# A change to a kernel

A Trainium2 kernel in Tile. Each change is traced through the code before it is run; then its result is given, and at the end why.

## The inputs

From the reference program:

~~~python
kernel_name = 'mk_adj_seq_d1_adj_256_870abe'
def setup_inputs(seed: int = 0):
    np.random.seed(seed)
    _w = jnp.asarray
    def _rec_inputs():
        import jax
        import jax.numpy as jnp
        _gk = jax.random.key(seed)
        x = -9.806e-05 + 1 * jax.random.normal(jax.random.fold_in(_gk, 1), (16, 1024, 256), jnp.float32)
        _a = jax.random.bernoulli(jax.random.fold_in(_gk, 2), 0.00390625, (1024, 1024))
        _a = jnp.logical_or(_a, jnp.swapaxes(_a, -1, -2))
        _a = jnp.logical_or(_a, jnp.eye(1024, dtype=bool))
        _af = _a.astype(jnp.float32)
        _af = _af * jax.random.uniform(jax.random.fold_in(_gk, 3), (1024, 1024), jnp.float32, 0.05, 0.189921)
        adj = _af
        return x, adj
    x, adj = _rec_inputs()
    def _L0_gnn_setup():
        import jax, jax.numpy as jnp
        import numpy as np
        B, C, D = (16, 128, 256)
        key = jax.random.key(seed)
        ks = jax.random.split(key, 12)
        s = 0.05
        return {'h_t': jax.random.normal(ks[0], (B, C, D), jnp.float32), 'A_a': jax.random.normal(ks[1], (C, C), jnp.float32) * s, 'A_m': jax.random.normal(ks[2], (C, C), jnp.float32) * s, 'W1': jax.random.normal(ks[3], (2 * D, D), jnp.float32) * s, 'b1': jax.random.normal(ks[4], (D,), jnp.float32) * s, 'W2': jax.random.normal(ks[5], (D, 1), jnp.float32) * s, 'b2': jax.random.normal(ks[6], (1,), jnp.float32) * s, 'Wa': jax.random.normal(ks[7], (D, D), jnp.float32) * s, 'ba': jax.random.normal(ks[8], (D,), jnp.float32) * s, 'Wm': jax.random.normal(ks[9], (D, D), jnp.float32) * s, 'bm': jax.random.normal(ks[10], (D,), jnp.float32) * s, 'beta1': jnp.float32(1.0), 'beta2': jnp.float32(1.0), 'beta3': jnp.float32(1.0)}
    _L0_gnn_all = _L0_gnn_setup()
    _L0_gnn_in = {k: v for k, v in _L0_gnn_all.items() if k in ('W1', 'b1', 'W2', 'b2', 'Wa', 'ba', 'Wm', 'bm', 'beta1', 'beta2', 'beta3', )}
    del _L0_gnn_all
    return {
        "x": x,
        "adj": adj,
        "L0_gnn_W1": _L0_gnn_in["W1"],
        "L0_gnn_b1": _L0_gnn_in["b1"],
        "L0_gnn_W2": _L0_gnn_in["W2"],
        "L0_gnn_b2": _L0_gnn_in["b2"],
        "L0_gnn_Wa": _L0_gnn_in["Wa"],
        "L0_gnn_ba": _L0_gnn_in["ba"],
        "L0_gnn_Wm": _L0_gnn_in["Wm"],
        "L0_gnn_bm": _L0_gnn_in["bm"],
        "L0_gnn_beta1": _L0_gnn_in["beta1"],
        "L0_gnn_beta2": _L0_gnn_in["beta2"],
        "L0_gnn_beta3": _L0_gnn_in["beta3"],
    }
~~~

## The kernel

This version passes the check below.

~~~python
from contextlib import ExitStack
import concourse.bass as bass
import concourse.tile as tile
from concourse import bass_isa, mybir
from concourse._compat import with_exitstack
FP = mybir.dt.float32
FR = mybir.dt.float32r
I32 = mybir.dt.int32
AF = mybir.ActivationFunctionType
ALU = mybir.AluOpType
AX = mybir.AxisListType
P = 128
@with_exitstack
def kernel_body(
    ctx: ExitStack,
    tc: tile.TileContext,
    x: bass.AP,
    xT: bass.AP,
    adj: bass.AP,
    adjT: bass.AP,
    W1: bass.AP,
    b1: bass.AP,
    W2: bass.AP,
    b2: bass.AP,
    Wa: bass.AP,
    ba: bass.AP,
    Wm: bass.AP,
    bm: bass.AP,
    beta1: bass.AP,
    beta2: bass.AP,
    beta3: bass.AP,
    out: bass.AP,
):
    nc = tc.nc
    B, N, D = x.shape
    NT = N // P
    DC = D // P
    GB = 4
    NG = B // GB
    GD = GB * D
    W = 64
    NW = P // W
    TW = 5
    E = TW * P
    S = 24
    V = 32
    HALVES = [[0], [0], [0, 1], [1], [1]]
    OFF = [0, V, 2 * V, 4 * V, 5 * V, 6 * V]
    RC = 5 + S
    BIG = float(N * N)
    assert D == 256 and DC == 2 and NW == 2 and S % 8 == 0
    const = ctx.enter_context(tc.tile_pool(name="const", bufs=1))
    dram = ctx.enter_context(tc.tile_pool(name="dram", bufs=1, space=bass.MemoryType.DRAM))
    table = [dram.tile([N, 2 * GD], FP, name=f"table{g}") for g in range(NG)]
    adj_flat = adjT.rearrange("v (u one) -> (v u) one", one=1)
    x_rows = x.rearrange("b n d -> n b d")
    xT_rows = xT.rearrange("b (c p) n -> p (b c) n", p=P)
    def load_rows(src, n, name):
        t = const.tile([P, n], FP, name=name)
        nc.scalar.dma_start(t, bass.AP(tensor=src.tensor, offset=src.offset, ap=[[0, P], [1, n]]))
        return t
    def load_weights(src, name):
        t = const.tile([P, DC, D], FP, name=name)
        nc.scalar.dma_start(t, src.rearrange("(c p) k -> p c k", p=P))
        return t
    w_u = load_weights(W1[0:D], "w_u")
    w_v = load_weights(W1[D:2 * D], "w_v")
    b1_b = load_rows(b1, D, "b1_b")
    w2_b = load_rows(W2, D, "w2_b")
    b2_b = load_rows(b2, 1, "b2_b")
    def fixed(shape, name, dt=FP):
        return const.tile(shape, dt, name=name)
    ones = fixed([P, 2], "ones")
    nc.vector.memset(ones[:, 0:1], 1.0)
    nc.vector.memset(ones[:, 1:2], -1.0)
    ukey = fixed([P, N], "ukey")
    nc.vector.tensor_tensor_scan(ukey, ones[:, 0:1].to_broadcast([P, N]), ones[:, 1:2].to_broadcast([P, N]),
                                 float(N + 1), ALU.mult, ALU.add)
    upto = fixed([P, E], "upto")
    nc.vector.tensor_scalar(upto, ukey[:, :E], -1.0, float(N), ALU.mult, ALU.add)
    rows32 = fixed([P, 32], "rows32")
    nc.vector.transpose(rows32, upto[:, :32])
    row = rows32[:, 0:1]
    for q in range(1, P // 32):
        sl = slice(32 * q, 32 * q + 32)
        nc.vector.tensor_scalar(row[sl], row[sl], float(32 * q), None, ALU.add)
    late = fixed([P, 1], "late")
    nc.vector.tensor_scalar(late, row, float(W), None, ALU.is_ge)
    soon = fixed([P, 1], "soon")
    nc.vector.tensor_scalar(soon, row, float(W), None, ALU.is_lt)
    inw = fixed([P, 1], "inw")
    nc.vector.scalar_tensor_tensor(inw, late, -float(W), row, ALU.mult, ALU.add)
    upper = fixed([P, 1], "upper")
    nc.vector.tensor_scalar(upper, inw, float(V), None, ALU.is_ge)
    lower = fixed([P, 1], "lower")
    nc.vector.tensor_scalar(lower, inw, float(V), None, ALU.is_lt)
    MID = TW // 2
    until = fixed([P, 1], "until")
    nc.vector.tensor_scalar(until, upper, float((TW - 1 - MID) * P), float((MID + 1) * P), ALU.mult, ALU.add)
    since = fixed([P, 1], "since")
    nc.vector.tensor_scalar(since, upper, float(MID * P), None, ALU.mult)
    base = fixed([P, 1], "base")
    nc.vector.tensor_scalar(base, upper, float(E), None, ALU.mult)
    ahead = fixed([P, P], "ahead")
    below = fixed([P, P], "below")
    hv = fixed([P, 2 * NW, 1], "hv")
    for q in range(2 * NW):
        nc.vector.tensor_tensor(hv[:, q, :], late if q // 2 else soon, upper if q % 2 else lower, ALU.mult)
    nc.vector.memset(below, 0.0)
    for q in range(2 * NW):
        c = slice(q * V, (q + 1) * V)
        nc.vector.tensor_scalar(ahead[:, c], upto[:, c], row, hv[:, q, :], ALU.is_le if q % 2 else ALU.is_gt, ALU.mult)
        if q % 2:
            nc.vector.tensor_scalar(ahead[:, c], ahead[:, c], -1.0, None, ALU.mult)
            nc.vector.tensor_copy(below[:, c], hv[:, q - 1, :].to_broadcast([P, V]))
    slot_of = fixed([P, NW, TW], "slot_of")
    for w in range(NW):
        nc.vector.tensor_scalar(slot_of[:, w, :], upto[:, :TW], float(P), row, ALU.mult, ALU.add)
    swap = fixed([P, P], "swap", FR)
    for w in range(NW):
        nc.vector.tensor_scalar(swap[:, w * W:(w + 1) * W], upto[:, (1 - w) * W:(2 - w) * W], row, None, ALU.is_equal)
    ident = fixed([P, P], "ident")
    nc.vector.tensor_scalar(ident, upto[:, :P], row, None, ALU.is_equal)
    place = fixed([P, 2, V], "place")
    nc.vector.tensor_copy(place.rearrange("p k v -> p (k v)"), upto[:, :W])
    slot, nth = upto, upto[:, :S]
    unit = fixed([P, P], "unit", FR)
    nc.vector.tensor_scalar(unit, upto[:, :P], 0.0, None, ALU.is_ge)
    edge = fixed([P, 1], "edge")
    nc.vector.tensor_scalar(edge, inw, 0.0, None, ALU.is_equal)
    def spread(parts, v):
        nc.vector.tensor_copy(parts, v)
        nc.vector.tensor_tensor(parts[W:], v[W:], parts[W:].bitcast(FP), ALU.subtract)
        nc.vector.tensor_scalar(parts, parts.bitcast(FP), edge, None, ALU.mult)
    b1_p = fixed([P, D], "b1_p", FR)
    spread(b1_p, b1_b)
    bias_p = fixed([P, D], "bias_p", FR)
    uidx = const.tile([P, NT * NW, TW], I32, name="uidx")
    vidx = const.tile([P, NT * NW, TW], I32, name="vidx")
    val = const.tile([P, NT * NW, TW], FP, name="val")
    onehot = const.tile([P, NT * NW, OFF[TW]], mybir.dt.bfloat16, name="onehot")
    whose = const.tile([P, NT * NW, E], mybir.dt.uint8, name="whose")
    thr = const.tile([P, NT], FP, name="thr")
    rest = const.tile([P, NT], FP, name="rest")
    nc.gpsimd.memset(val, 0.0)
    turns = const.tile([P, NT + 1], I32, name="turns")
    main = ctx.enter_context(ExitStack())
    gat = main.enter_context(tc.tile_pool(name="gat", bufs=1))
    one = main.enter_context(tc.tile_pool(name="one", bufs=1))
    big = main.enter_context(tc.tile_pool(name="big", bufs=2))
    hts = main.enter_context(tc.tile_pool(name="hts", bufs=NT + 2))
    wk = main.enter_context(tc.tile_pool(name="wk", bufs=3))
    psc = main.enter_context(tc.tile_pool(name="psc", bufs=2, space=bass.MemoryType.PSUM))
    psa = main.enter_context(tc.tile_pool(name="psa", bufs=1, space=bass.MemoryType.PSUM))
    psm = main.enter_context(tc.tile_pool(name="psm", bufs=2, space=bass.MemoryType.PSUM))
    def small(name):
        return psm.tile([P, 512], FP, name="misc")
    def aside(vt):
        return psc.tile([P, GD], FP, name="pc") if vt < EARLY else small("pl")
    def lists(vt):
        key = big.tile([P, N], FP, name="key", bufs=2)
        nc.sync.dma_start(key, adjT[vt * P:(vt + 1) * P, :])
        yield
        R = wk.tile([P, RC], FP, name="R", bufs=2)
        top = R[:, 5:5 + S]
        count = wk.tile([P, 1], FP, name="count", bufs=2)
        unread = one.tile([P, N], mybir.dt.uint8, name="unread")
        nc.vector.scalar_tensor_tensor(key, key, 0.0, ukey, ALU.not_equal, ALU.mult)
        nc.scalar.activation(unread, key, AF.Sign, accum_out=count)
        for s in range(0, S, 8):
            yield
            nc.vector.max(top[:, s:s + 8], key)
            if s + 8 < S:
                nc.vector.scalar_tensor_tensor(key, key, top[:, s + 7:s + 8], key, ALU.is_lt, ALU.mult)
        used = wk.tile([P, S], FP, name="used", bufs=2)
        nc.vector.tensor_scalar(used, top, 0.0, None, ALU.is_gt, ALU.add, accum_out=R[:, 0:1])
        nc.vector.tensor_scalar(R[:, 2:3], row, float(N), float(vt * P * N), ALU.mult, ALU.add)
        nc.vector.memset(R[:, 3:4], 1.0)
        nc.vector.tensor_copy(R[:, 4:5], inw)
        yield
        pw = aside(vt)
        nc.tensor.matmul(pw[:, 0:1], ahead, R[:, 0:1], start=True, stop=True)
        nc.tensor.matmul(pw[:, 1:2], below, R[:, 0:1], start=True, stop=True)
        yield
        first = R[:, 1:2]
        nc.vector.tensor_tensor(first, pw[:, 0:1], base, ALU.add)
        from_ = wk.tile([P, 1], FP, name="from", bufs=2)
        nc.vector.tensor_tensor(from_, pw[:, 1:2], since, ALU.max)
        held = wk.tile([P, 1], FP, name="held", bufs=2)
        nc.vector.tensor_scalar(held, first, -1.0, until, ALU.mult, ALU.add)
        nc.vector.tensor_scalar(held, held, 0.0, R[:, 0:1], ALU.max, ALU.min)
        nc.vector.scalar_tensor_tensor(held, first, from_, held, ALU.is_ge, ALU.mult)
        nc.vector.tensor_tensor(R[:, 0:1], held, first, ALU.add)
        nc.vector.tensor_tensor(rest[:, vt:vt + 1], count, held, ALU.subtract)
        mark = big.tile([P, E], FP, name="made")
        nc.vector.tensor_scalar(mark, slot, R[:, 0:1], None, ALU.is_lt)
        none = wk.tile([P, 1], FP, name="none", bufs=2)
        nc.vector.tensor_scalar(none, held, 0.0, float(N + 1), ALU.is_equal, ALU.mult)
        nc.vector.tensor_scalar(held, held, -1.0, None, ALU.add)
        nc.vector.scalar_tensor_tensor(mark, slot, first, mark, ALU.is_ge, ALU.mult)
        last = wk.tile([P, 1], FP, name="last", bufs=2)
        nc.vector.scalar_tensor_tensor(used, nth, held, top, ALU.is_equal, ALU.mult, accum_out=last)
        nc.vector.tensor_tensor(thr[:, vt:vt + 1], last, none, ALU.add)
        yield
        RR = wk.tile([P, NW, RC], FP, name="RR", bufs=2)
        few = wk.tile([P, E], mybir.dt.uint8, name="few", bufs=2)
        nc.scalar.copy(few, mark)
        for w, mine in enumerate((soon, late)):
            nc.vector.tensor_scalar(RR[:, w, :], R, mine, None, ALU.mult)
            for h in range(2):
                nc.scalar.dma_start(whose[h * W:(h + 1) * W, vt * NW + w, :], few[w * W:(w + 1) * W])
        pe = aside(vt)
        for j in range(TW):
            nc.tensor.matmul(pe[:, j * NW * RC:(j + 1) * NW * RC], mark[:, j * P:(j + 1) * P],
                             RR.rearrange("p w r -> p (w r)"), start=True, stop=True)
        yield
        M = NW * TW
        L = wk.tile([P, M, RC], FP, name="L", bufs=2)
        nc.scalar.copy(L.rearrange("p (w j) r -> p w j r", w=NW),
                       pe[:, :M * RC].rearrange("p (j w r) -> p w j r", w=NW, r=RC))
        yield
        s_of = wk.tile([P, M], FP, name="s_of", bufs=2)
        nc.vector.tensor_tensor(s_of, slot_of.rearrange("p w j -> p (w j)"), L[:, :, 1], ALU.subtract)
        eq = wk.tile([P, M, S], FP, name="eq", bufs=1)
        nc.vector.tensor_tensor(eq, nth.unsqueeze(1).to_broadcast([P, M, S]),
                                s_of.unsqueeze(2).to_broadcast([P, M, S]), ALU.is_equal)
        nc.vector.tensor_tensor(eq, eq, L[:, :, 5:], ALU.mult)
        k_of = wk.tile([P, M], FP, name="k_of", bufs=2)
        nc.vector.tensor_reduce(k_of, eq, AX.X, ALU.add)
        sl = slice(vt * NW, (vt + 1) * NW)
        nc.vector.tensor_scalar(uidx[:, sl].rearrange("p w j -> p (w j)"), k_of, -1.0, float(N), ALU.mult, ALU.add)
        nc.vector.tensor_tensor(k_of, L[:, :, 2], k_of, ALU.subtract)
        nc.vector.scalar_tensor_tensor(k_of, L[:, :, 3], -BIG, k_of, ALU.mult, ALU.add)
        nc.vector.tensor_scalar(vidx[:, sl].rearrange("p w j -> p (w j)"), k_of, BIG + N, None, ALU.add)
        col = L.rearrange("p (w j) r -> p w j r", w=NW)
        for q in range(2):
            j = slice(q * MID, q * MID + MID + 1)
            nc.vector.tensor_tensor(
                onehot[:, sl, q * 3 * V:(q + 1) * 3 * V].rearrange("p w (j v) -> p w j v", j=3),
                place[:, q, :].unsqueeze(1).unsqueeze(1).to_broadcast([P, NW, 3, V]),
                col[:, :, j, 4:5].to_broadcast([P, NW, 3, V]), ALU.is_equal)
        wanted.extend((i, j) for i in range(vt * NW, (vt + 1) * NW) for j in range(TW))
    wanted = []
    def fetch_val(n):
        for i, j in wanted[:n]:
            nc.gpsimd.indirect_dma_start(
                out=val[:, i, j:j + 1], out_offset=None, in_=adj_flat,
                in_offset=bass.IndirectOffsetOnAxis(ap=vidx[:, i, j:j + 1], axis=0),
                bounds_check=N * N - 1, oob_is_err=False)
        del wanted[:n]
    longest = const.tile([P, NT], FP, name="longest")
    def count_rest():
        most = const.tile([P, 1], FP, name="most")
        nc.vector.tensor_reduce(most, longest, AX.X, ALU.max)
        nc.vector.tensor_copy(turns[:, :NT], longest)
        nc.vector.tensor_copy(turns[:, NT:], most)
    due = {}
    def after(step, f):
        due.setdefault(step, []).append(f)
    hTs = {}
    def load_hT(k):
        g, nt = divmod(k, NT)
        hTs[k] = hts.tile([P, GB, DC, P], FP, name="hT")
        nc.sync.dma_start(hTs[k].rearrange("p b c n -> p (b c) n"),
                          xT_rows[:, g * GB * DC:(g + 1) * GB * DC, nt * P:(nt + 1) * P])
    def copy_h(k):
        g, nt = divmod(k, NT)
        nc.scalar.dma_start(table[g][nt * P:(nt + 1) * P, GD:].rearrange("n (b d) -> n b d", b=GB),
                            x_rows[nt * P:(nt + 1) * P, g * GB:(g + 1) * GB, :])
    def half_product(p, hT, wt, h, begun):
        for bb in range(2):
            for i in range(DC):
                nc.tensor.matmul(p[:, bb * D:(bb + 1) * D], hT[:, 2 * h + bb, i, :], wt[:, i, :],
                                 start=(i == 0 and not begun), stop=(i == DC - 1), skip_group_check=begun)
    def add_row(p, parts):
        nc.tensor.matmul(p, unit, parts.unsqueeze(1).to_broadcast([P, 2, D]),
                         start=True, stop=False, skip_group_check=True)
    def rows(k):
        g, nt = divmod(k, NT)
        tab = big.tile([P, GD], FP, name="tab")
        for h in range(2):
            step = yield
            c = slice(2 * h * D, (2 * h + 2) * D)
            p = small("p")
            half_product(p, hTs[k], w_u, h, False)
            nc.scalar.copy(tab[:, c], p)
        after(step + 1, lambda: nc.sync.dma_start(table[g][nt * P:(nt + 1) * P, :GD], tab))
    cuts = {}
    def halves(k):
        X = cuts[k] = big.tile([P, NW, GD], FR, name="X")
        low = one.tile([P, GD], FR, name="low")
        for h in range(2):
            step = yield
            c = slice(2 * h * D, (2 * h + 2) * D)
            p = small("p")
            add_row(p, b1_p)
            half_product(p, hTs[k], w_v, h, True)
            nc.scalar.copy(X[:, 0, c], p)
            after(step + 1, lambda c=c, p=p: nc.vector.tensor_tensor(
                low[:, c], p, X[:, 0, c].bitcast(FP), ALU.subtract))
        yield
        nc.scalar.copy(X[W:, 1, :], X[W:, 0, :].bitcast(FP))
        for h in range(2):
            yield
            c = slice(2 * h * D, (2 * h + 2) * D)
            pl = small("pl")
            nc.tensor.matmul(pl, swap, low[:, c], start=True, stop=True)
            for w in range(NW):
                s = slice((1 - w) * W, (2 - w) * W)
                nc.scalar.copy(X[s, w, c], pl[s])
    NF = 5
    fetched = []
    for i in range(NF):
        t = gat.tile([P, 2 * GD], FP, name=f"fetched{i}")
        nc.gpsimd.memset(t, 0.0)
        fetched.append(t)
    def chain(*gens):
        for gen in gens:
            yield from gen
    EARLY = 3
    engines = mybir.EngineType
    main.enter_context(tc.manual_schedule(
        engines={engines.PE, engines.DVE, engines.Activation, engines.Pool, engines.SP}))
    def do(step):
        for f in due.pop(step, ()):
            f()
    def go(gen, step):
        try:
            gen.send(step)
        except StopIteration:
            pass
    pair = [lists(0), lists(1)]
    next(pair[0])
    load_hT(0)
    next(pair[1])
    load_hT(1)
    made, at = 2, 0
    OP = 2 * NT
    piece = parts = None
    for m in range(OP):
        step = m - OP - 10
        k, h = divmod(m, 2)
        if h == 0:
            if k + 2 < NT:
                load_hT(k + 2)
            copy_h(k)
            piece = rows(k)
            next(piece)
        go(piece, step)
        if m in (4, 5, 6, 10, 11):
            if m == 4:
                parts = halves(0)
                next(parts)
            go(parts, step)
        for _ in range((m + 1) * 10 * EARLY // OP - m * 10 * EARLY // OP):
            i = at % 2 if pair[at % 2] else (at + 1) % 2
            at += 1
            if pair[i] and next(pair[i], 0) == 0:
                pair[i] = lists(made) if made < EARLY else None
                made += 1
                if pair[i]:
                    next(pair[i])
                if made == 3:
                    fetch_val(2)
        do(step)
        if m == OP - 6:
            w_a = load_weights(Wa, "w_a")
            w_m = load_weights(Wm, "w_m")
            bias = load_rows(bm, D, "bias")
            ba_b = load_rows(ba, D, "ba_b")
            be1 = load_rows(beta1, 1, "be1")
            be2 = load_rows(beta2, 1, "be2")
            be3 = load_rows(beta3, 1, "be3")
    for i in range(2):
        for _ in pair[i] or ():
            pass
    do(-10)
    load_hT(NT)
    copy_h(NT)
    def scale_late():
        nc.vector.tensor_scalar(ba_b, ba_b, be2, None, ALU.mult)
        nc.vector.scalar_tensor_tensor(bias, bias, be3, ba_b, ALU.mult, ALU.add)
        spread(bias_p, bias)
        nc.vector.tensor_scalar(w_a, w_a, be2, None, ALU.mult)
        nc.vector.tensor_scalar(w_m, w_m, be3, None, ALU.mult)
    after(3, scale_late)
    T = TW * NW
    BS = NG * NT
    def where(n):
        k, s = divmod(n, T)
        g, vt = divmod(k, NT)
        w, j = divmod(s, TW)
        return k, g, vt, w, j
    marks, pcs, accs, evs, hbs, LTs, lefts = {}, {}, {}, {}, {}, {}, {}
    def fetch(n):
        k, g, vt, w, j = where(n)
        nc.gpsimd.indirect_dma_start(
            out=fetched[n % NF], out_offset=None, in_=table[g],
            in_offset=bass.IndirectOffsetOnAxis(ap=uidx[:, vt * NW + w, j:j + 1], axis=0),
            bounds_check=N - 1, oob_is_err=False)
    def load_mark(q):
        marks[q] = big.tile([P, E], FR, name="mark")
        nc.scalar.copy(marks[q], whose[:, q % (NT * NW), :])
    def expand(n):
        k, g, vt, w, j = where(n)
        pcs[n] = psc.tile([P, GD], FP, name="pc")
        for h in range(2):
            c = slice(2 * h * D, (2 * h + 2) * D)
            nc.tensor.matmul(pcs[n][:, c], marks[n // TW][:, j * P:(j + 1) * P], cuts[k][:, w, c],
                             start=True, stop=True)
    def left_adj(n):
        k, g, vt, w, j = where(n)
        i = vt * NW + w
        m = len(HALVES[j])
        lefts[n] = wk.tile([P, m, GB, 2, V], FP, name=f"left{m}", bufs=3 if m == 1 else 1)
        nc.scalar.activation(lefts[n][:, :m, :, 0, :],
                             onehot[:, i, OFF[j]:OFF[j + 1]].rearrange("p (q v) -> p q v", q=m).unsqueeze(2)
                             .to_broadcast([P, m, GB, V]), AF.Copy, scale=val[:, i, j:j + 1])
    def gate(n):
        k, g, vt, w, j = where(n)
        t = big.tile([P, GB, D], FP, name="t")
        nc.vector.tensor_tensor(t, fetched[n % NF][:, :GD].rearrange("p (b d) -> p b d", b=GB),
                                pcs.pop(n).rearrange("p (b d) -> p b d", b=GB), ALU.add)
        sc = wk.tile([P, GB], FP, name="sc")
        for b in range(GB):
            nc.vector.scalar_tensor_tensor(t[:, b, :], t[:, b, :], 0.0, w2_b,
                                           ALU.max, ALU.mult, accum_out=sc[:, b:b + 1])
        gt = wk.tile([P, GB], FP, name="gt")
        nc.scalar.activation(gt, sc, AF.Sigmoid, bias=b2_b)
        for b in range(GB):
            m = len(HALVES[j])
            nc.scalar.activation(lefts[n][:, :m, b, 1, :], lefts[n][:, :m, b, 0, :], AF.Copy, scale=gt[:, b:b + 1])
    def aggregate(n):
        k, g, vt, w, j = where(n)
        left, f = lefts.pop(n), fetched[n % NF]
        for i, q in enumerate(HALVES[j]):
            first = j == (MID if q else 0)
            if first:
                accs[q] = psa.tile([P, 2, D], FP, name=f"acc{q}")
            for b in (0, 2, 1, 3):
                half, pair = divmod(b, 2)
                nc.tensor.matmul(accs[q][half * 2 * V:(half + 1) * 2 * V, pair, :],
                                 left[:, i, b].rearrange("p k v -> p (k v)"), f[:, GD + b * D:GD + (b + 1) * D],
                                 start=(first and pair == 0), stop=(j == (TW - 1 if q else MID)),
                                 skip_group_check=True)
    def half_end(n, q):
        evs[q] = one.tile([P, 2, D], FP, name=f"ev{q}")
        nc.scalar.copy(evs[q], accs.pop(q))
    def turn_over(k, w, q, step):
        if w == 0 and q == 0:
            LTs[k] = one.tile([P, 2, DC, 2, 2, P], FP, name="LT")
        LT = LTs[k]
        pt = small("pt")
        ev = evs.pop(q)
        for i in range(4):
            pair, c = divmod(i, DC)
            nc.tensor.transpose(pt[:, i * P:(i + 1) * P], ev[:, pair, c * P:(c + 1) * P], ident)
        v = slice(w * W + q * V, w * W + (q + 1) * V)
        nc.scalar.copy(LT.rearrange("p a c b k v -> p (a c b k) v")[:, :, v], pt.rearrange("p (i v) -> p i v", v=V))
        if not q:
            return
        v = slice(w * W, (w + 1) * W)
        def times_h():
            m = LT.rearrange("p a c b k v -> p (a c) b k v")[:, :, :, 0, v]
            nc.vector.tensor_tensor(m, m, hTs[k].rearrange("p (b a) c n -> p (a c) b n", b=2)[:, :, :, v], ALU.mult)
            if w == NW - 1:
                del hTs[k]
        after(step + 1, times_h)
    def block_end(k):
        g, vt = divmod(k, NT)
        hb = hbs[k]
        for h in range(2):
            for bb in range(2):
                step = yield
                if bb == 0:
                    pz = small("pz")
                    add_row(pz, bias_p)
                for i, wt in enumerate((w_m, w_a)):
                    for c in range(DC):
                        nc.tensor.matmul(pz[:, bb * D:(bb + 1) * D], LTs[k][:, bb, c, h, i, :], wt[:, c, :],
                                         start=False, stop=(i == 1 and c == DC - 1), skip_group_check=True)
            def add(h=h, pz=pz):
                nc.vector.scalar_tensor_tensor(hb[:, 2 * h:2 * h + 2, :], hb[:, 2 * h:2 * h + 2, :], be1,
                                               pz.rearrange("p (b d) -> p b d", b=2), ALU.mult, ALU.add)
            after(step + 1, add)
        after(step + 2, lambda: nc.sync.dma_start(
            out[g * GB:(g + 1) * GB, vt * P:(vt + 1) * P, :].rearrange("b p d -> p b d"), hb))
        del hbs[k], LTs[k]
    more = chain(*[lists(vt) for vt in range(EARLY, NT)])
    end = parts = piece = None
    load_mark(0)
    for n in range(2):
        expand(n)
    left_adj(0)
    for n in range(NF):
        fetch(n)
        fetch_val(2)
    total = BS * T
    for n in range(total + T):
        k, s = divmod(n, T)
        g, vt = divmod(k, NT)
        if s == 0 and k < BS:
            hbs[k] = big.tile([P, GB, D], FP, name="h_blk")
            nc.sync.dma_start(hbs[k], x_rows[vt * P:(vt + 1) * P, g * GB:(g + 1) * GB, :])
        if 1 <= n <= total:
            aggregate(n - 1)
            fetch_val(2)
            if n - 1 + NF < total:
                fetch(n - 1 + NF)
            if n % TW in (0, MID + 1):
                half_end(n - 1, 0 if n % TW else 1)
        if n < total:
            gate(n)
            if n + 1 < total:
                left_adj(n + 1)
        if n % TW == 1 and n // TW + 1 < total // TW:
            load_mark(n // TW + 1)
        do(n)
        if 0 < n < total:
            next(more, None)
        if s == 1 and k > 0:
            turn_over(k - 1, 1, 1, n)
        if s in (3, 4, 5, 6) and 0 < k <= BS:
            if s == 3:
                end = block_end(k - 1)
                next(end)
            go(end, n)
        if s == 7 and k < BS:
            turn_over(k, 0, 0, n)
            turn_over(k, 0, 1, n)
        if s == 9 and k < BS:
            turn_over(k, 1, 0, n)
        if k + 1 < BS and s in (0, 2, 3, 4, 7):
            if s == 0:
                parts = halves(k + 1)
                next(parts)
            go(parts, n)
        if s == 2 and k + NT + 1 < NG * NT:
            load_hT(k + NT + 1)
            copy_h(k + NT + 1)
        if n in (2, 3) or s in (8, 9) and k + NT + 1 < NG * NT:
            if s in (2, 8):
                piece = rows(NT if s == 2 else k + NT + 1)
                next(piece)
            go(piece, n)
        if n + 2 < total:
            expand(n + 2)
        if n == 60:
            nc.gpsimd.partition_all_reduce(longest, rest, P, bass_isa.ReduceOp.max)
            after(n + 12, count_rest)
    assert not due and next(more, None) is None
    main.close()
    any_left = nc.values_load(turns[0:1, NT:NT + 1], min_val=0, max_val=N,
                              skip_runtime_bounds_check_because="a count of at most N")
    with tc.If(any_left > 0):
        with ExitStack() as s2:
            fb = s2.enter_context(tc.tile_pool(name="fb", bufs=1))
            fw = s2.enter_context(tc.tile_pool(name="fw", bufs=2))
            fps = s2.enter_context(tc.tile_pool(name="fps", bufs=1, space=bass.MemoryType.PSUM))
            for vt in range(NT):
                hb = fb.tile([P, B, D], FP, name="fb_h")
                nc.sync.dma_start(hb, x_rows[vt * P:(vt + 1) * P, :, :])
                pvb = fb.tile([P, B, D], FP, name="fb_pv")
                for b in range(B):
                    hT = fw.tile([P, DC, P], FP, name="fb_hT")
                    nc.sync.dma_start(hT, xT_rows[:, b * DC:(b + 1) * DC, vt * P:(vt + 1) * P])
                    pp = fps.tile([P, D], FP, name="fb_pp")
                    for c in range(DC):
                        nc.tensor.matmul(pp, hT[:, c, :], w_v[:, c, :], start=(c == 0), stop=(c == DC - 1))
                    nc.vector.tensor_tensor(pvb[:, b, :], pp, b1_b, ALU.add)
                adj_b = fb.tile([P, N], FP, name="fb_adj")
                nc.sync.dma_start(adj_b, adjT[vt * P:(vt + 1) * P, :])
                key = fb.tile([P, N], FP, name="fb_key")
                nc.vector.scalar_tensor_tensor(key, adj_b, 0.0, ukey, ALU.not_equal, ALU.mult)
                nc.vector.scalar_tensor_tensor(key, key, thr[:, vt:vt + 1], key, ALU.is_lt, ALU.mult)
                am = fb.tile([P, 2, B, D], FP, name="fb_am")
                nc.vector.memset(am, 0.0)
                f = fb.tile([P, 2 * GD], FP, name="fb_f")
                nc.vector.memset(f, 0.0)
                n_turns = nc.values_load(turns[0:1, vt:vt + 1], min_val=0, max_val=N,
                                         skip_runtime_bounds_check_because="a count of at most N")
                with tc.For_i(0, n_turns, 1):
                    top = fw.tile([P, 8], FP, name="fb_top")
                    nc.vector.max(top, key)
                    idx = fw.tile([P, 1], I32, name="fb_idx")
                    nc.vector.tensor_scalar(idx, top[:, 0:1], -1.0, float(N), ALU.mult, ALU.add)
                    v1 = fw.tile([P, 1], FP, name="fb_val")
                    pick = fw.tile([P, N], FP, name="fb_pick", bufs=1)
                    nc.vector.scalar_tensor_tensor(pick, ukey, top[:, 0:1], adj_b, ALU.is_equal, ALU.mult,
                                                   accum_out=v1)
                    nc.vector.scalar_tensor_tensor(key, key, top[:, 0:1], key, ALU.is_lt, ALU.mult)
                    for g in range(NG):
                        nc.gpsimd.indirect_dma_start(
                            out=f, out_offset=None, in_=table[g],
                            in_offset=bass.IndirectOffsetOnAxis(ap=idx, axis=0),
                            bounds_check=N - 1, oob_is_err=False)
                        sc = fw.tile([P, GB], FP, name="fb_sc")
                        for b in range(GB):
                            hid = fw.tile([P, D], FP, name="fb_hid")
                            nc.vector.tensor_tensor(hid, f[:, b * D:(b + 1) * D], pvb[:, g * GB + b, :], ALU.add)
                            nc.vector.scalar_tensor_tensor(hid, hid, 0.0, w2_b, ALU.max, ALU.mult,
                                                           accum_out=sc[:, b:b + 1])
                        wt = fw.tile([P, GB], FP, name="fb_wt")
                        nc.scalar.activation(wt, sc, AF.Sigmoid, bias=b2_b)
                        nc.vector.tensor_scalar(wt, wt, v1, None, ALU.mult)
                        for b in range(GB):
                            hu = f[:, GD + b * D:GD + (b + 1) * D]
                            gb = g * GB + b
                            nc.vector.scalar_tensor_tensor(am[:, 0, gb, :], hu, v1, am[:, 0, gb, :],
                                                           ALU.mult, ALU.add)
                            nc.vector.scalar_tensor_tensor(am[:, 1, gb, :], hu, wt[:, b:b + 1], am[:, 1, gb, :],
                                                           ALU.mult, ALU.add)
                nc.vector.tensor_tensor(am[:, 0], am[:, 0], hb, ALU.mult)
                ob = out[:, vt * P:(vt + 1) * P, :].rearrange("b p d -> p b d")
                nc.sync.dma_start(hb, ob)
                for b in range(B):
                    pt = fps.tile([P, 2, DC, P], FP, name="fb_pt")
                    lt = fw.tile([P, 2, DC, P], FP, name="fb_lt")
                    for k in range(2):
                        for c in range(DC):
                            nc.tensor.transpose(pt[:, k, c, :], am[:, k, b, c * P:(c + 1) * P], ident)
                    nc.vector.tensor_copy(lt, pt)
                    pz = fps.tile([P, D], FP, name="fb_pz")
                    for k, w in enumerate((w_m, w_a)):
                        for c in range(DC):
                            nc.tensor.matmul(pz, lt[:, k, c, :], w[:, c, :],
                                             start=(k == 0 and c == 0), stop=(k == 1 and c == DC - 1))
                    nc.vector.tensor_tensor(hb[:, b, :], pz, hb[:, b, :], ALU.add)
                nc.sync.dma_start(ob, hb)
_W = ["W1", "b1", "W2", "b2", "Wa", "ba", "Wm", "bm", "beta1", "beta2", "beta3"]
_OUTS = [((16, 1024, 256), "float32")]
def kernel(**inputs):
    import numpy as _np
    import concourse.bacc as _bacc
    import concourse.tile as _tile
    from concourse import mybir as _mybir
    from concourse.bass_utils import run_bass_kernel_spmd as _run
    nc = _bacc.Bacc("TRN2", target_bir_lowering=False, num_devices=1)
    x, adj = _np.asarray(inputs["x"]), _np.asarray(inputs["adj"])
    laid = {"x": x, "xT": x.transpose(0, 2, 1), "adj": adj, "adjT": adj.T}
    for name in _W:
        a = _np.asarray(inputs["L0_gnn_" + name])
        laid[name] = a if name in ("W1", "Wa", "Wm") else a.reshape(-1)
    arrays, args = {}, []
    for name, a in laid.items():
        a = _np.ascontiguousarray(a)
        arrays[f"in_{name}_dram"] = a
        args.append(nc.dram_tensor(f"in_{name}_dram", a.shape, _mybir.dt.from_np(a.dtype), kind="ExternalInput").ap())
    for i, (shape, dtype) in enumerate(_OUTS):
        dt = _mybir.dt.from_np(_np.dtype(dtype))
        args.append(nc.dram_tensor(f"out_{i}_dram", shape, dt, kind="ExternalOutput").ap())
    with _tile.TileContext(nc) as tc:
        kernel_body(tc, *args)
    r = _run(nc, [arrays], core_ids=[0])
    return r.results[0]["out_0_dram"]
~~~

## The check

Each version is built for the chip and then run in the instruction-level simulator with its race detector on. The run must end, and the outputs must be finite and agree with the reference within bounds. A version can fail by a data race, a semaphore race, a deadlock, NaN or inf, wrong values, a read of memory that it has not written, or a refusal by the build. The simulator fills memory that was never written with NaN and refuses most reads of bytes that still belong to an earlier tile. Tile gives a tile its slot at its first write; tiles of one tag take their slots in the order in which the code first writes them, while other ready work may be reordered; a deadlock over slots is found when the kernel is built.

## Change 1, to the kernel above

~~~diff
--- before.py
+++ after.py
@@ -70,6 +70,8 @@
     b2_b = load_rows(b2, 1, "b2_b")
     def fixed(shape, name, dt=FP):
         return const.tile(shape, dt, name=name)
+    zero = fixed([P, 1], "zero")
+    nc.vector.memset(zero, 0.0)
     ones = fixed([P, 2], "ones")
     nc.vector.memset(ones[:, 0:1], 1.0)
     nc.vector.memset(ones[:, 1:2], -1.0)
@@ -156,14 +158,14 @@
     def small(name):
         return psm.tile([P, 512], FP, name="misc")
     def aside(vt):
-        return psc.tile([P, GD], FP, name="pc") if vt < EARLY else small("pl")
+        return psc.tile([P, GD], FP, name="pc") if vt < 2 else small("pl")
     def lists(vt):
         key = big.tile([P, N], FP, name="key", bufs=2)
         nc.sync.dma_start(key, adjT[vt * P:(vt + 1) * P, :])
         yield
-        R = wk.tile([P, RC], FP, name="R", bufs=2)
+        R = wk.tile([P, RC], FP, name="R", bufs=4)
         top = R[:, 5:5 + S]
-        count = wk.tile([P, 1], FP, name="count", bufs=2)
+        count = wk.tile([P, 1], FP, name="count", bufs=4)
         unread = one.tile([P, N], mybir.dt.uint8, name="unread")
         nc.vector.scalar_tensor_tensor(key, key, 0.0, ukey, ALU.not_equal, ALU.mult)
         nc.scalar.activation(unread, key, AF.Sign, accum_out=count)
@@ -172,7 +174,7 @@
             nc.vector.max(top[:, s:s + 8], key)
             if s + 8 < S:
                 nc.vector.scalar_tensor_tensor(key, key, top[:, s + 7:s + 8], key, ALU.is_lt, ALU.mult)
-        used = wk.tile([P, S], FP, name="used", bufs=2)
+        used = wk.tile([P, S], FP, name="used", bufs=4)
         nc.vector.tensor_scalar(used, top, 0.0, None, ALU.is_gt, ALU.add, accum_out=R[:, 0:1])
         nc.vector.tensor_scalar(R[:, 2:3], row, float(N), float(vt * P * N), ALU.mult, ALU.add)
         nc.vector.memset(R[:, 3:4], 1.0)
@@ -184,36 +186,37 @@
         yield
         first = R[:, 1:2]
         nc.vector.tensor_tensor(first, pw[:, 0:1], base, ALU.add)
-        from_ = wk.tile([P, 1], FP, name="from", bufs=2)
+        from_ = wk.tile([P, 1], FP, name="from", bufs=4)
         nc.vector.tensor_tensor(from_, pw[:, 1:2], since, ALU.max)
-        held = wk.tile([P, 1], FP, name="held", bufs=2)
+        held = wk.tile([P, 1], FP, name="held", bufs=4)
         nc.vector.tensor_scalar(held, first, -1.0, until, ALU.mult, ALU.add)
         nc.vector.tensor_scalar(held, held, 0.0, R[:, 0:1], ALU.max, ALU.min)
         nc.vector.scalar_tensor_tensor(held, first, from_, held, ALU.is_ge, ALU.mult)
         nc.vector.tensor_tensor(R[:, 0:1], held, first, ALU.add)
         nc.vector.tensor_tensor(rest[:, vt:vt + 1], count, held, ALU.subtract)
+        yield
         mark = big.tile([P, E], FP, name="made")
         nc.vector.tensor_scalar(mark, slot, R[:, 0:1], None, ALU.is_lt)
-        none = wk.tile([P, 1], FP, name="none", bufs=2)
+        none = wk.tile([P, 1], FP, name="none", bufs=4)
         nc.vector.tensor_scalar(none, held, 0.0, float(N + 1), ALU.is_equal, ALU.mult)
         nc.vector.tensor_scalar(held, held, -1.0, None, ALU.add)
         nc.vector.scalar_tensor_tensor(mark, slot, first, mark, ALU.is_ge, ALU.mult)
-        last = wk.tile([P, 1], FP, name="last", bufs=2)
+        last = wk.tile([P, 1], FP, name="last", bufs=4)
         nc.vector.scalar_tensor_tensor(used, nth, held, top, ALU.is_equal, ALU.mult, accum_out=last)
         nc.vector.tensor_tensor(thr[:, vt:vt + 1], last, none, ALU.add)
-        yield
         RR = wk.tile([P, NW, RC], FP, name="RR", bufs=2)
         few = wk.tile([P, E], mybir.dt.uint8, name="few", bufs=2)
         nc.scalar.copy(few, mark)
         for w, mine in enumerate((soon, late)):
             nc.vector.tensor_scalar(RR[:, w, :], R, mine, None, ALU.mult)
+        yield
+        for w in range(NW):
             for h in range(2):
                 nc.scalar.dma_start(whose[h * W:(h + 1) * W, vt * NW + w, :], few[w * W:(w + 1) * W])
         pe = aside(vt)
         for j in range(TW):
             nc.tensor.matmul(pe[:, j * NW * RC:(j + 1) * NW * RC], mark[:, j * P:(j + 1) * P],
                              RR.rearrange("p w r -> p (w r)"), start=True, stop=True)
-        yield
         M = NW * TW
         L = wk.tile([P, M, RC], FP, name="L", bufs=2)
         nc.scalar.copy(L.rearrange("p (w j) r -> p w j r", w=NW),
@@ -232,6 +235,8 @@
         nc.vector.tensor_tensor(k_of, L[:, :, 2], k_of, ALU.subtract)
         nc.vector.scalar_tensor_tensor(k_of, L[:, :, 3], -BIG, k_of, ALU.mult, ALU.add)
         nc.vector.tensor_scalar(vidx[:, sl].rearrange("p w j -> p (w j)"), k_of, BIG + N, None, ALU.add)
+        wanted.extend((i, j) for i in range(vt * NW, (vt + 1) * NW) for j in range(TW))
+        yield
         col = L.rearrange("p (w j) r -> p w j r", w=NW)
         for q in range(2):
             j = slice(q * MID, q * MID + MID + 1)
@@ -239,7 +244,6 @@
                 onehot[:, sl, q * 3 * V:(q + 1) * 3 * V].rearrange("p w (j v) -> p w j v", j=3),
                 place[:, q, :].unsqueeze(1).unsqueeze(1).to_broadcast([P, NW, 3, V]),
                 col[:, :, j, 4:5].to_broadcast([P, NW, 3, V]), ALU.is_equal)
-        wanted.extend((i, j) for i in range(vt * NW, (vt + 1) * NW) for j in range(TW))
     wanted = []
     def fetch_val(n):
         for i, j in wanted[:n]:
@@ -257,14 +261,17 @@
     due = {}
     def after(step, f):
         due.setdefault(step, []).append(f)
+    order = [(g, vt) for h in range(2) for g in range(2) for vt in range(h * NT // 2, (h + 1) * NT // 2)]
+    again = [(g, vt) for g, vt in order if vt >= NT // 2]
+    order += [(g, vt) for g in range(2, NG) for vt in range(NT)]
     hTs = {}
     def load_hT(k):
-        g, nt = divmod(k, NT)
+        g, nt = k
         hTs[k] = hts.tile([P, GB, DC, P], FP, name="hT")
         nc.sync.dma_start(hTs[k].rearrange("p b c n -> p (b c) n"),
                           xT_rows[:, g * GB * DC:(g + 1) * GB * DC, nt * P:(nt + 1) * P])
     def copy_h(k):
-        g, nt = divmod(k, NT)
+        g, nt = k
         nc.scalar.dma_start(table[g][nt * P:(nt + 1) * P, GD:].rearrange("n (b d) -> n b d", b=GB),
                             x_rows[nt * P:(nt + 1) * P, g * GB:(g + 1) * GB, :])
     def half_product(p, hT, wt, h, begun):
@@ -276,7 +283,7 @@
         nc.tensor.matmul(p, unit, parts.unsqueeze(1).to_broadcast([P, 2, D]),
                          start=True, stop=False, skip_group_check=True)
     def rows(k):
-        g, nt = divmod(k, NT)
+        g, nt = k
         tab = big.tile([P, GD], FP, name="tab")
         for h in range(2):
             step = yield
@@ -284,6 +291,8 @@
             p = small("p")
             half_product(p, hTs[k], w_u, h, False)
             nc.scalar.copy(tab[:, c], p)
+            if h == 1 and k in again:
+                del hTs[k]
         after(step + 1, lambda: nc.sync.dma_start(table[g][nt * P:(nt + 1) * P, :GD], tab))
     cuts = {}
     def halves(k):
@@ -294,7 +303,7 @@
             c = slice(2 * h * D, (2 * h + 2) * D)
             p = small("p")
             add_row(p, b1_p)
-            half_product(p, hTs[k], w_v, h, True)
+            half_product(p, hTs[order[k]], w_v, h, True)
             nc.scalar.copy(X[:, 0, c], p)
             after(step + 1, lambda c=c, p=p: nc.vector.tensor_tensor(
                 low[:, c], p, X[:, 0, c].bitcast(FP), ALU.subtract))
@@ -311,13 +320,9 @@
     NF = 5
     fetched = []
     for i in range(NF):
-        t = gat.tile([P, 2 * GD], FP, name=f"fetched{i}")
-        nc.gpsimd.memset(t, 0.0)
-        fetched.append(t)
-    def chain(*gens):
-        for gen in gens:
-            yield from gen
-    EARLY = 3
+        fetched.append(gat.tile([P, 2 * GD], FP, name=f"fetched{i}"))
+    def clear(i):
+        nc.scalar.copy(fetched[i], zero.to_broadcast([P, 2 * GD]))
     engines = mybir.EngineType
     main.enter_context(tc.manual_schedule(
         engines={engines.PE, engines.DVE, engines.Activation, engines.Pool, engines.SP}))
@@ -329,41 +334,39 @@
             gen.send(step)
         except StopIteration:
             pass
-    pair = [lists(0), lists(1)]
-    next(pair[0])
-    load_hT(0)
-    next(pair[1])
-    load_hT(1)
-    made, at = 2, 0
+    made = [lists(vt) for vt in range(NT)]
+    for i in range(2):
+        next(made[i])
+    turn = [order[i] for i in (*range(2 * NT // 2, 3 * NT // 2), *range(NT // 2))]
+    turn += [(1, vt) for _, vt in turn]
+    for i in range(NT):
+        load_hT(turn[i])
     OP = 2 * NT
+    m = 0
     piece = parts = None
-    for m in range(OP):
-        step = m - OP - 10
-        k, h = divmod(m, 2)
-        if h == 0:
-            if k + 2 < NT:
-                load_hT(k + 2)
-            copy_h(k)
-            piece = rows(k)
-            next(piece)
-        go(piece, step)
-        if m in (4, 5, 6, 10, 11):
-            if m == 4:
+    for t in range(1, 11):
+        step = t - 100
+        do(step)
+        for i in (2, 3, 0, 1):
+            if i < 2 or 5 <= t < 10:
+                next(made[i], None)
+        while m < t * OP // 10:
+            if m % 2 == 0:
+                copy_h(turn[m // 2])
+                piece = rows(turn[m // 2])
+                next(piece)
+            go(piece, step)
+            if m % 3 == 0 and m // 3 < NF:
+                clear(m // 3)
+            m += 1
+        if t in (7, 8, 9, 10):
+            if t == 7:
                 parts = halves(0)
                 next(parts)
             go(parts, step)
-        for _ in range((m + 1) * 10 * EARLY // OP - m * 10 * EARLY // OP):
-            i = at % 2 if pair[at % 2] else (at + 1) % 2
-            at += 1
-            if pair[i] and next(pair[i], 0) == 0:
-                pair[i] = lists(made) if made < EARLY else None
-                made += 1
-                if pair[i]:
-                    next(pair[i])
-                if made == 3:
-                    fetch_val(2)
-        do(step)
-        if m == OP - 6:
+            if t == 10:
+                go(parts, step)
+        if t == 8:
             w_a = load_weights(Wa, "w_a")
             w_m = load_weights(Wm, "w_m")
             bias = load_rows(bm, D, "bias")
@@ -371,26 +374,23 @@
             be1 = load_rows(beta1, 1, "be1")
             be2 = load_rows(beta2, 1, "be2")
             be3 = load_rows(beta3, 1, "be3")
+    do(11 - 100)
     for i in range(2):
-        for _ in pair[i] or ():
-            pass
-    do(-10)
-    load_hT(NT)
-    copy_h(NT)
+        load_hT(turn[NT + i])
+        copy_h(turn[NT + i])
     def scale_late():
         nc.vector.tensor_scalar(ba_b, ba_b, be2, None, ALU.mult)
         nc.vector.scalar_tensor_tensor(bias, bias, be3, ba_b, ALU.mult, ALU.add)
         spread(bias_p, bias)
         nc.vector.tensor_scalar(w_a, w_a, be2, None, ALU.mult)
         nc.vector.tensor_scalar(w_m, w_m, be3, None, ALU.mult)
-    after(3, scale_late)
+    after(8, scale_late)
     T = TW * NW
     BS = NG * NT
     def where(n):
         k, s = divmod(n, T)
-        g, vt = divmod(k, NT)
         w, j = divmod(s, TW)
-        return k, g, vt, w, j
+        return k, *order[k], w, j
     marks, pcs, accs, evs, hbs, LTs, lefts = {}, {}, {}, {}, {}, {}, {}
     def fetch(n):
         k, g, vt, w, j = where(n)
@@ -400,7 +400,7 @@
             bounds_check=N - 1, oob_is_err=False)
     def load_mark(q):
         marks[q] = big.tile([P, E], FR, name="mark")
-        nc.scalar.copy(marks[q], whose[:, q % (NT * NW), :])
+        nc.scalar.copy(marks[q], whose[:, order[q // NW][1] * NW + q % NW, :])
     def expand(n):
         k, g, vt, w, j = where(n)
         pcs[n] = psc.tile([P, GD], FP, name="pc")
@@ -418,7 +418,7 @@
                              .to_broadcast([P, m, GB, V]), AF.Copy, scale=val[:, i, j:j + 1])
     def gate(n):
         k, g, vt, w, j = where(n)
-        t = big.tile([P, GB, D], FP, name="t")
+        t = one.tile([P, GB, D], FP, name="t")
         nc.vector.tensor_tensor(t, fetched[n % NF][:, :GD].rearrange("p (b d) -> p b d", b=GB),
                                 pcs.pop(n).rearrange("p (b d) -> p b d", b=GB), ALU.add)
         sc = wk.tile([P, GB], FP, name="sc")
@@ -462,12 +462,12 @@
         v = slice(w * W, (w + 1) * W)
         def times_h():
             m = LT.rearrange("p a c b k v -> p (a c) b k v")[:, :, :, 0, v]
-            nc.vector.tensor_tensor(m, m, hTs[k].rearrange("p (b a) c n -> p (a c) b n", b=2)[:, :, :, v], ALU.mult)
+            nc.vector.tensor_tensor(m, m, hTs[order[k]].rearrange("p (b a) c n -> p (a c) b n", b=2)[:, :, :, v], ALU.mult)
             if w == NW - 1:
-                del hTs[k]
+                del hTs[order[k]]
         after(step + 1, times_h)
     def block_end(k):
-        g, vt = divmod(k, NT)
+        g, vt = order[k]
         hb = hbs[k]
         for h in range(2):
             for bb in range(2):
@@ -486,20 +486,32 @@
         after(step + 2, lambda: nc.sync.dma_start(
             out[g * GB:(g + 1) * GB, vt * P:(vt + 1) * P, :].rearrange("b p d -> p b d"), hb))
         del hbs[k], LTs[k]
-    more = chain(*[lists(vt) for vt in range(EARLY, NT)])
-    end = parts = piece = None
+    advance = {0: (2,), 1: (2, 3), 2: (3,), 3: (2,), 4: (3,), 5: (2,), 6: (3,), 7: (2,), 8: (3,), 9: (2,), 10: (3,)}
+    for i in range(4, NT):
+        for o in (0, 4, 5, 6, 7, 8, 9, 11, 13, 15, 17):
+            advance[20 * (i - 3) + o] = (i,)
+    loads = dict(zip((2, 6, 9, 13, 17, 23), turn[NT + 2:]))
+    at = dict(zip((1, 5, 7, 8, 9, 11, 15, 17, 18, 19, 21, 25, 27, 28, 29, 31), (k for k in turn[NT:] for _ in range(2))))
+    loads.update(zip((58, 64, 66, 68, 70, 72, 93, 103), again))
+    loads.update(zip((74, 80, 86, 90, 113, 123, 133, 143), ((2, vt) for vt in range(NT))))
+    at.update(zip((10 * i + s for i in range(7, 15) for s in (8, 9)), ((2, vt) for vt in range(NT) for _ in range(2))))
+    loads.update(zip((173, 183, 193, 203, 206, 209, 214, 223), ((3, vt) for vt in range(NT))))
+    at.update(zip((178, 179, 188, 189, 198, 199, 208, 209, 211, 215, 217, 218, 219, 221, 228, 229),
+                  ((3, vt) for vt in range(NT) for _ in range(2))))
+    begun = set(turn)
+    end = parts = piece = last = None
     load_mark(0)
     for n in range(2):
         expand(n)
+    for n in range(NF):
+        fetch_val(2)
+        fetch(n)
     left_adj(0)
-    for n in range(NF):
-        fetch(n)
-        fetch_val(2)
     total = BS * T
     for n in range(total + T):
         k, s = divmod(n, T)
-        g, vt = divmod(k, NT)
         if s == 0 and k < BS:
+            g, vt = order[k]
             hbs[k] = big.tile([P, GB, D], FP, name="h_blk")
             nc.sync.dma_start(hbs[k], x_rows[vt * P:(vt + 1) * P, g * GB:(g + 1) * GB, :])
         if 1 <= n <= total:
@@ -516,8 +528,8 @@
         if n % TW == 1 and n // TW + 1 < total // TW:
             load_mark(n // TW + 1)
         do(n)
-        if 0 < n < total:
-            next(more, None)
+        for i in advance.get(n, ()):
+            next(made[i], None)
         if s == 1 and k > 0:
             turn_over(k - 1, 1, 1, n)
         if s in (3, 4, 5, 6) and 0 < k <= BS:
@@ -535,20 +547,22 @@
                 parts = halves(k + 1)
                 next(parts)
             go(parts, n)
-        if s == 2 and k + NT + 1 < NG * NT:
-            load_hT(k + NT + 1)
-            copy_h(k + NT + 1)
-        if n in (2, 3) or s in (8, 9) and k + NT + 1 < NG * NT:
-            if s in (2, 8):
-                piece = rows(NT if s == 2 else k + NT + 1)
+        if n in loads:
+            load_hT(loads[n])
+            if loads[n] not in begun or n < 30:
+                copy_h(loads[n])
+        if n in at:
+            if at[n] != last:
+                last = at[n]
+                piece = rows(last)
                 next(piece)
             go(piece, n)
         if n + 2 < total:
             expand(n + 2)
-        if n == 60:
+        if n == 100:
             nc.gpsimd.partition_all_reduce(longest, rest, P, bass_isa.ReduceOp.max)
             after(n + 12, count_rest)
-    assert not due and next(more, None) is None
+    assert not due and not hTs and all(next(x, None) is None for x in made)
     main.close()
     any_left = nc.values_load(turns[0:1, NT:NT + 1], min_val=0, max_val=N,
                               skip_runtime_bounds_check_because="a count of at most N")
~~~

### Trace

1. The hunks, in order.
   - `zero` [P,1] is added in `const`.
   - `aside` uses `pc` only for vt<2, otherwise tag `misc`.
   - `R`, `count`, `used`, `from`, `held`, `none`, `last` go to 4 bufs.
   - The yields of `lists` move, and `whose`, `pe`, `L` and `wanted` regroup around them.
   - `order` and `again` are new. `load_hT`, `copy_h` and `rows` take tuples, and `rows` may delete `hTs[k]`.
   - `fetched` is cleared on ScalarE.
   - The prologue is rewritten, and `scale_late` moves to step 8.
   - `where`, `load_mark`, `times_h` and `block_end` index through `order`.
   - `t` moves to pool `one`.
   - `advance`, `loads` and `at` drive the main loop. The all-reduce moves to n==100.

2. Index lists with NT=8. `order` = (0,0..3),(1,0..3),(0,4..7),(1,4..7),(2,0..7),(3,0..7), which is 32 entries = BS. `turn` = (0,4..7),(0,0..3),(1,4..7),(1,0..3), 16 entries. `loads` takes `turn[10:]`, six items for six keys. The first `at` zip has 16 keys for 8 tiles twice. No key repeats between updates. Nothing runs short.

3. Stages of `lists`: call 1 loads the key; call 2 makes R, count and Sign; calls 3 to 5 run the maxes (5 ends with `used`); 6 issues `pw`; 7 makes held and rest; 8 makes mark, thr, few and RR; 9 does whose, pe and L; 10 does uidx, vidx and wanted; 11 does onehot. Lists 0 and 1 make call 1 before the loop and calls 2 to 11 at t=1..10. Lists 2 and 3 make calls 1 to 5 at t=5..9. List 2 makes call 6 at n=0, 7 at 1, 8 at 3, 9 at 5, 10 at 7; list 3 makes them at 1, 2, 4, 6, 8. List i≥4 has eleven offsets from 20(i-3): call 6 at +8, 7 at +9, 9 at +13, 10 at +15.

4. Do two `key` slots deadlock the SP queue? The key of list 0 is last read in call 5 at t=4, likewise list 1. List 2 loads at t=5 and comes first in `(2, 3, 0, 1)`, still after t=4. Keys of 2 and 3 end at t=9; list 4 loads at n=20. Two slots suffice.

5. Other `lists` tags. `R` lives from call 2 to call 8: lists 0 and 1 from t=1 to t=7, lists 2 and 3 from t=6 to n=3 and 4, so at most four for `bufs=4`. `made`, `few` and `RR` live from call 8 to 9, two at a time. `L` lives from call 9 to 11: list 2 over n=5..9 and list 3 over n=6..10, two for two bufs.

6. Are the `misc` banks overcommitted now that vt=2 uses them? At n=0, `pw` of list 2 is allocated, then `halves(1)` takes `p`: two live, and `at` has no key 0. At n=1 `do(1)` reads `p` for `low`, call 7 reads `pw`, list 3 takes its `pw`, and rows take the other bank. At n=2 call 7 frees it before halves allocates. Call 9 drains `pe` within its own call.

7. A middle block for the same tag. At s=8 the list's `pw` is live, and rows take one and drain it. At s=9 call 7 frees `pw` before `turn_over`. At s=3 `do` frees the halves `p`, `pe` comes and goes, then `pz` is taken. At s=4 `pz` and `pl` are live. At s=5 the old `pz` is consumed in `do(5)`, then new `pz` and possibly a rows `p`. At s=7 `do` frees `pz` first. No allocation finds two held. For `pc`, lists 0 and 1 hold both over t=5..6 and finish at t=8, before `expand(0)`. PSUM pools total 4+2+2 = 8 banks.

8. `hts` has 10 slots. Frees by `times_h` come at n=10(k+1)+2, inside `do(n)`, before loads. The prologue loads 8, rows free (0,4..7), two more make 6. Loads at 2, 6, 9 give 7 each, with (1,4) freed after 5 and (1,5) after 8. At 23 there are 6. At 58: (1,1..3),(0,4)=4. At 68, 6; at 74, 8; at 80, 9; 82 frees one; 86 gives 9; 90 gives (0,4..7),(1,4),(1,5),(2,0..3)=10. Each of 93, 103, 113, 123, 133, 143 follows a free one step earlier: 10. At 173 the count is 8; at 209, (2,4..7),(3,0..5)=10; 212 frees, 214 is 10; 222 frees, 223 is 10. The tightest point is exactly full, never eleven, so the SP load always waits on earlier instructions.

9. Does a deleted `hTs` entry get used before reloading? `halves(k+1)` reads first at n=10k. (0,4) is needed at 70 and loaded at 58; (1,4) at 110 against 70; (1,6) at 130 against 93; (1,7) at 140 against 103; (2,4) by rows at 118 against 113; (3,7) by rows at 228 against 223. All exist. The final free at n=322 empties the dictionary, and the last due item is the output store at 328, below 330.

10. Tables against gathers. Group 1 is first gathered at n=36; its last rows are at 31, store at 32, copy at 23. Group 2 is gathered from 156; last store 150, copy 143. Group 3 from 236; last store 230, copy 223. Reloads of `again` at n≥58 skip `copy_h`, whose columns were already written. Group 0 stores end with `do(11 - 100)`. The Trainium skill says that a DMA reading an earlier DMA's bytes needs its completion semaphore ("DMA: Bandwidth & Descriptors"); the table is a tile, so these dependencies are tracked, and program order has writes first.

11. List products before use. The five prologue `fetch_val(2)` cover vt=0, and `left_adj(0)` follows. vt=1 is fetched at n=1..5, read from n=9. vt=2 is wanted at n=7, fetched 8..12, read from 19. vt=7 has uidx and wanted at 95, fetched by 100; fetch(110) is at 106 and `left_adj(110)` at 109. `rest` of vt=7 is written at 89, before the all-reduce at 100. `load_mark` for block 2 is at 16, after `whose` at 5.

12. Clears: `m % 3 == 0` gives m=0,3,6,9,12, hence all five tiles. The copy reads a [P,1] SBUF broadcast of memset zeros and writes SBUF fp32, legal for ScalarE; the gathers come later, so rows skipped by the first gather into a tile read zeros.

13. `tab` with two bufs: at t=2 tab 0 ends and tab 1 begins; tab 0 is stored at the head of t=3. At t=7 tabs 4 and 5 overlap, with 4 stored at t=8. Main-loop stores run in `do` before the next rows call. `t` with one buffer is touched by VectorE only. `scale_late` at 8 precedes the first `block_end` at 13. SBUF shrinks: `t` saves 4096 bytes, while small tags add about 800.

14. Forecast: no place yields a fault. The riskiest new access is the `hts` load at n=90 and the later full-ring loads; `do(n)` with `times_h` at 82, 92, 102 and so on, ahead of each load, closes it. The version should pass.

Verdict before the run: it passes the check (chance of passing: 88 in 100).

### Result

The version passed the check. It also gave the right result on a Trainium2 chip.

## Why change 1 passed

A near version deadlocked:

~~~text
DeadlockException: Deadlock detected!
Tile misc_517 (needed by I-518, InstMatmult from kernel.py::280) is waiting for a slot of tag 'misc' (without tag= or offset=, a tile's tag is its name) of pool 'psm' (bufs=2); all of that tag's slots are held by misc_505, misc_508.
If the tiles on a line above must be live at the same time, raise bufs= for their tag or give some of them another tag.
  line 666, in kernel: with _tile.TileContext(nc) as tc:
~~~

From that version to this one:

~~~diff
--- before.py
+++ after.py
@@ -349,5 +349,5 @@
         do(step)
         for i in (2, 3, 0, 1):
-            if i < 2 or t >= 5:
+            if i < 2 or 5 <= t < 10:
                 next(made[i], None)
         while m < t * OP // 10:
@@ -487,5 +487,5 @@
             out[g * GB:(g + 1) * GB, vt * P:(vt + 1) * P, :].rearrange("b p d -> p b d"), hb))
         del hbs[k], LTs[k]
-    advance = {0: (2, 3), 1: (2,), 2: (3,), 3: (2,), 4: (3,), 5: (2,), 6: (3,), 7: (2,), 8: (3,)}
+    advance = {0: (2,), 1: (2, 3), 2: (3,), 3: (2,), 4: (3,), 5: (2,), 6: (3,), 7: (2,), 8: (3,), 9: (2,), 10: (3,)}
     for i in range(4, NT):
         for o in (0, 4, 5, 6, 7, 8, 9, 11, 13, 15, 17):
@@ -504,8 +504,8 @@
     for n in range(2):
         expand(n)
+    for n in range(NF):
+        fetch_val(2)
+        fetch(n)
     left_adj(0)
-    for n in range(NF):
-        fetch(n)
-        fetch_val(2)
     total = BS * T
     for n in range(total + T):
~~~

The place that decides is tag `misc` of pool `psm` (`bufs=2`). Lists 2 and 3 both take their `pw` from it through `aside(vt)`: list 3 did so before the change, and `vt < 2` newly sends list 2 there. `if i < 2 or 5 <= t < 10` stops both lists after call 5, at t=9. Call 6, which writes `pw`, therefore comes at n=0 for list 2 and at n=1 for list 3. At n=0 `misc` holds list 2's `pw` and the `p` of `halves(1)`. At n=1 `do(1)` reads `p`, then `(2, 3)` lets list 2 read its `pw` before list 3 writes one.

The near version had `t >= 5`, so both lists made call 6 at t=10. Their reads came only in call 7, at n=0. Between them, still at t=10, `rows` (m=14) calls `small("p")` and `half_product`. That matmul needs a third slot while the reads that would free one are placed later. The message shows this: `misc_517`, needed by an `InstMatmult`, waits on `misc_505` and `misc_508`. It does not say who wrote those two; the two `pw` tiles are likely, since the code has both live there.

The rule is in the code and the message: under `manual_schedule`, a third tile of a two-slot tag cannot be written before the reads that free a slot, and the build deadlocks when those reads wait, directly or not, for work placed behind that write on its engine.

The trace in hindsight. The forecast was right. Step 6 decided it: from n=0 to n=2 at most two `misc` tiles are live. The recount confirms ten `hTs` at n=90, 209 and 223, the last group 2 store at 150 before the gather at 156, and the `vt=7` values fetched by 100. Step 6 began at n=0, though, and step 7 took only `pc` in the prologue. The `misc` count at t=7..10, where the near version broke, was never written out; only the `t=5..9` of step 3 implies it. Step 14 ranked the `hts` ring highest. The pass settles that both rings suffice. No step rested on left-out lines.

To carry over. When generator stages that hold a PSUM tile across a yield are moved onto a shared two-slot tag under a manual schedule, count that tag's live tiles at every step, including the last prologue step, where the read may fall in the main loop.
